# A change to a kernel

A Trainium2 kernel in raw Bass. Each change is traced through the code before it is run; then its result is given, and at the end why.

## The kernel

This version passes the check below. Parts that the changes do not touch are left out, as marked.

~~~python
from contextlib import ExitStack
import numpy as np
import concourse.bass as bass
from concourse import mybir
from concourse.alu_op_type import AluOpType as ALU
ACT = mybir.ActivationFunctionType
AX = mybir.AxisListType
F32 = mybir.dt.float32
F16 = mybir.dt.float16
BF16 = mybir.dt.bfloat16
I32 = mybir.dt.int32
U32 = mybir.dt.uint32
P = 128
def gnn_kernel(nc, x, src, dst, edges, w1, b1, w2, b2, wneighT, wselfT, bself, out):
    N, D = x.shape
    E, FE = edges.shape
    HID = w1.shape[1]
    DH = D // P
    HB = HID // P
    CH = 8
    GE = CH * P
    G = -(-E // GE)
    GF = G - 1
    REPEATED = GF * GE - (E - GE)
    G0 = min(G, P)
    G1 = G - G0
    T = 2 * (-(-N // (2 * P)))
    NP = T * P
    TF = N // P
    REST = N - TF * P
    TN = TF + 1
    U = T // 2
    WIN = 48
    NW = -(-N // WIN)
    SLOTS = 6
    PARTS = 3
# ... lines 37 to 54 stand in the diff
    CT = P // 2
    KEYS = 2 * TN
    SC = 8
    ST = CT // SC
    BC = SC // 2
    KB = 7
    PAUSES = 3, 6
    GB = 4
    DB = CB - GB
    DT = 2 * DB
    GT = TN - DT
    NK = DB // KB
    CYCLE = 6
    GW = 32
    GC = 10
    GR = 2 * (P // GW) * GC
    GHALF = GC * (P // GW) // 2
    BURSTS = 2 * GT
    KEY0 = U // 2 - 3
# ... lines 74 to 81 stand in the diff
    with ctx:
        def sb(name, shape, dt):
            return ctx.enter_context(nc.sbuf_tensor(name, shape, dt))
        def sem(name):
            return ctx.enter_context(nc.semaphore(name))
        def sems(name, n=2):
            return [sem(f"{name}{q}") for q in range(n)]
        table = nc.dram_tensor("h1_table", (NP, 2 * D), F16).ap()
        xr = sb("xr", [P, T, D], F32)
        hreg = sb("hreg", [P, T, D], F32)
        h0T = hreg[:, :, :].rearrange("p t (h n) -> p t h n", h=DH)
        htab = hreg[:, :, :].rearrange("p t d -> p (t d)").bitcast(F16).rearrange("p (t d) -> p t d", t=T)
        sumT = hreg[:, :, :].rearrange("p t d -> p (t d)").rearrange("p (h n) -> p h n", h=DH)
        areg = sb("areg", [P, NP], F32)
        acc = areg
        adj = areg[:, :].bitcast(BF16)[:, 0:2 * P * TN].rearrange("p (q n h) -> p q n h", q=2, n=P)
        rs1 = sb("rs1", [P, T], F32)
        nm1 = sb("nm1", [P, T], F32)
        cntN = sb("cntN", [P, T], F32)
        invT = sb("invT", [P, T], F32)
        wide = sb("wide", [P, 5 * HID + 2 * GB * SL + max(G * CH, GHALF * D - 5 * HID - 2 * GB * SL, 2 * KB * SL)], F32)
        relT = wide[:, 5 * HID + 2 * GB * SL:5 * HID + 2 * GB * SL + G * CH].rearrange("p (g c) -> p g c", c=CH)
        base = sb("base", [1, G], I32)
# ... lines 105 to 122 left out
        iota = sb("iota", [P, WIN], F32)
# ... lines 124 to 137 left out
        deg = sb("deg", [FE, NM], F32)
# ... lines 139 to 175 left out
        edg = space[:, 0:SLOTS * CH * FE].bitcast(F32).rearrange("p (q c f) -> p q c f", c=CH, f=FE)
        oneh = oreg[:, :, :].rearrange("p a b -> p (a b)")[:, 0:PARTS * CH * WIN].rearrange(
            "p (q c w) -> p q c w", q=PARTS, c=CH)
        oneh_top = oreg[:, :, :].rearrange("p a b -> p (a b)").bitcast(BF16)[:, 0:2 * PARTS * CH * WIN].rearrange(
            "p (q c w d) -> p q c w d", q=PARTS, c=CH, d=2)[:, :, :, :, 1]
        ones_top = ones[:, :].bitcast(BF16).rearrange("p (n d) -> p n d", d=2)[:, 0:FE, 1]
        relP = relT[:, :, :].rearrange("p g c -> p (g c)").bitcast(F16).rearrange("p (g c d) -> p g c d", g=G, d=2)
# ... lines 183 to 185 left out
        dstT0 = hids[:, :, :, :].rearrange("p a b n -> p (a b n)")[:, 0:G * CH].rearrange("p (g c) -> p g c", c=CH)
        rows = kreg[:, :, :, :].rearrange("p k b s -> p (k b s)").bitcast(F16)[:, 0:CH * 2 * D].rearrange(
            "p (c d) -> p c d", c=CH)
        srcT = kreg[:, :, :, :].rearrange("p k b s -> p (k b s)")[:, 2 * GE:2 * GE + G * CH].bitcast(U32).rearrange(
# ... lines 190 to 192 left out
        dstT1 = areg[:, 4 * GE:4 * GE + G * CH].rearrange("p (g c) -> p g c", c=CH)
        oneb = oreg[:, :, :].rearrange("p a b -> p (a b)").bitcast(BF16)[:, 0:CH * WIN].rearrange(
# ... lines 195 to 202 left out
        s_base = sem("s_base")
        s_x = sems("s_x_", XPARTS)
# ... lines 205 to 215 left out
        s_ln0 = sem("s_ln0")
# ... lines 217 to 220 left out
        s_edges = sems("s_edges_", SLOTS)
        s_oneh = sems("s_oneh_", SLOTS)
        s_esum = sems("s_esum_", SLOTS)
        s_added = sems("s_added_", SLOTS)
# ... lines 225 to 285 left out
        n_self = sem("n_self")
        n_stage = sem("n_stage")
        n_rows = sem("n_rows")
        n_oneb = sem("n_oneb")
        n_sum = sem("n_sum")
        n_group = sem("n_group")
        n_done = sem("n_done")
        n_sumc = sem("n_sumc")
        n_neighp = sem("n_neighp")
        n_res = sem("n_res")
        n_out = sem("n_out")
        def edge_rows(g):
            return edges[bass.ds(g * GE, GE), :].rearrange("(p c) f -> p (c f)", c=CH)
        last_edge_rows = edges[E - GE:E, :].rearrange("(p c) f -> p (c f)", c=CH)
        def in_windows(eng):
            eng.wait_ge(s_flag, 1)
            return eng.value_load(flag[0:1, 0:1], min_val=0, max_val=1) < 1
        def in_places(eng):
            eng.wait_ge(s_flag1, 1)
            return eng.value_load(flag[0:1, 1:2], min_val=0, max_val=1) < 1
        def nodes_of(part):
            return part * XL, (part + 1) * XL if part < XPARTS - 1 else T
# ... lines 308 to 314 stand in the diff
        def load_index_table(sp, into, done, v):
            sp.dma_start(into[0:G0, 0, :], v[0:G0 * GE].rearrange("(g j) -> g j", g=G0)).then_inc(done, 16)
            for lo, hi in ((0, EVEN), (EVEN, G1 - 1)):
                sp.dma_start(into[lo:hi, 1, :], v[(G0 + lo) * GE:(G0 + hi) * GE].rearrange("(g j) -> g j", g=hi - lo)
                             ).then_inc(done, 16)
            sp.dma_start(into[G1 - 1:G1, 1, :], v[E - GE:E].rearrange("(g j) -> g j", g=1)).then_inc(done, 16)
        def transpose_table(pe, into, tab, c):
            for b, m in ((0, G0), (1, G1)):
                ins = pe.transpose(into[:, b * P:b * P + m],
                                   tab[0:m, b, :].rearrange("g (p c) -> g c p", c=CH)[:, c, :], ident[0:m, 0:m])
            return ins
        def mask_repeated(pool, v):
            return pool.affine_select(out=v, in_=v, compare_op=ALU.is_ge, fill=-NOKEY * 8, base=-REPEATED,
                                      pattern=[[1, CH]] + [[0, 2]] * (len(v.shape) - 2), channel_multiplier=CH)
        def tile_pairs(v, g):
            return v[:, bass.ds(g, 1), :, :].rearrange("p a c d -> p (a c) d")
        def tile_of(v, t):
            return v[:, bass.ds(t, 1), :].rearrange("p a d -> p (a d)")
        block = ctx.enter_context(nc.Block())
        @block.sync
        def _(sp):
            load_index_table(sp, rawi, s_raw, dst)
            def load(i, q, rows_of=None):
                if later(i):
                    sp.wait_ge(s_esum[q], i)
                sp.dma_start(edg[:, q, :, :].rearrange("p c f -> p (c f)"),
                             edge_rows(SLOTS * i + q) if rows_of is None else rows_of).then_inc(s_edges[q], 16)
            for q in range(SLOTS):
                load(0, q)
            def load_x(part):
                t = part * XL
                sp.dma_start(xr[:, t:t + XL, :],
                             x[t * P:(t + XL) * P, :].rearrange("(t p) d -> p t d", p=P)).then_inc(s_x[part], 16)
                if part == XPARTS - 1:
                    sp.dma_start(xr[0:REST, TF, :], x[TF * P:N, :]).then_inc(s_x[part], 16)
            def load_weights():
                sp.dma_start(b2bc[:, :], b2.rearrange("(a n) -> a n", a=1).broadcast_to([P, D])).then_inc(s_w, 16)
                sp.dma_start(bsbc[:, :], bself.rearrange("(a n) -> a n", a=1).broadcast_to([P, D])).then_inc(s_w, 16)
                sp.dma_start(w1a[0:FE, :], w1[0:FE, :]).then_inc(s_w, 16)
                sp.dma_start(w1b[:, :, :], w1[FE:FE + D, :].rearrange("(h p) n -> p h n", p=P)).then_inc(s_w, 16)
                sp.dma_start(w2s[:, :, :], w2.rearrange("(h p) n -> p h n", p=P)).then_inc(s_w, 16)
                sp.dma_start(wns[:, :, :], wneighT.rearrange("(h p) n -> p h n", p=P)).then_inc(s_w, 16)
                sp.dma_start(wss[:, :, :], wselfT.rearrange("(h p) n -> p h n", p=P)).then_inc(s_w, 16)
                with nc.allow_non_contiguous_dma(reason="a bias on the partitions"):
                    sp.dma_start(b1T[:, :], b1.rearrange("(h p) -> p h", p=P)).then_inc(s_w, 16)
            sp.wait_ge(s_zero, 2)
            load_x(0)
            load_weights()
            for part in range(1, AHEAD):
                load_x(part)
            with sp.If(in_windows(sp)):
                def load_slots(i):
# ... lines 367 to 376 stand in the diff
            with sp.Else():
                for part in range(AHEAD, XPARTS):
                    load_x(part)
                def load_any(g, rows_of=None):
                    sp.wait_ge(a_group, g)
                    sp.dma_start(edg[:, 0, :, :].rearrange("p c f -> p (c f)"),
                                 edge_rows(g) if rows_of is None else rows_of).then_inc(a_edges, 16)
                loop(sp, load_any, 1, GF)
                load_any(GF, last_edge_rows)
            def store_h1(i, q):
                u = 2 * i + q
                sp.wait_ge(s_tab[q], i + 1)
                sp.dma_start(table[bass.ds(2 * u * P, 2 * P), :].rearrange("(t p) d -> p t d", p=P),
                             htab[:, bass.ds(2 * u, 2), :]).then_inc(n_table, 16)
            def store_two(i):
                store_h1(i, 0)
                store_h1(i, 1)
            loop(sp, store_two, 0, U // 2)
            store_h1(U // 2, 0)
            with sp.If(in_places(sp)):
                def result(t, m, q, n=P):
                    sp.wait_ge(s_res, m + 1)
# ... lines 399 to 403 left out
                loop(sp, cycle, 0, GT - 1)
# ... lines 405 to 408 left out
            with sp.Else():
# ... lines 410 to 415 left out
                loop(sp, any_result, 0, TF)
                any_result(TF, REST)
                sp.wait_ge(n_out, 16 * TN)
        @block.gpsimd
        def _(pool):
            pool.memset(xr[:, TF:T, :], 0.0).then_inc(s_zero, 1)
# ... lines 422 to 428 left out
            pool.iota(iota[:, :], pattern=[[1, WIN]], base=0, channel_multiplier=0,
# ... lines 430 to 432 left out
            pool.iota(limit[:, :], pattern=[[LIMIT[0] * P, 2]], base=LIMIT[1], channel_multiplier=LIMIT[0],
# ... lines 434 to 462 left out
            with pool.If(in_windows(pool)):
                pool.wait_ge(s_w, 8 * 16)
                loop(pool, add_b2, 0, U)
            with pool.Else():
# ... lines 467 to 469 left out
                loop(pool, add_b2, 0, U)
# ... lines 471 to 481 left out
            with pool.If(in_places(pool)):
                pool.wait_ge(n_table, 16 * U)
# ... lines 484 to 492 left out
            with pool.Else():
                pool.wait_ge(n_trc, 2 * CH)
                mask_repeated(pool, dstT1[:, GF, :]).then_inc(s_masked, 2)
                def any_group(n):
                    pool.wait_ge(n_table, 16 * U)
# ... lines 498 to 501 left out
                loop(pool, any_group, 1, G + 1)
        @block.scalar
        def _(act):
            for c in range(CH):
                act.wait_ge(s_idx_tr, c + 1)
                act.activation(relP[:, :, c, :], bank[c % 2][:, 0:G].unsqueeze(2).broadcast_to([P, G, 2]),
                               ACT.Copy).then_inc(s_idx_act, 1)
            unused = space[:, SLOTS * CH * FE:SLOTS * CH * FE + 8 * D].bitcast(F32).rearrange("p (q n) -> p q n", q=8)
            def passes(part):
                lo, hi = nodes_of(part)
                act.wait_ge(s_x[part], 32 if part == XPARTS - 1 else 16)
                for t in range(lo, hi):
                    if t % 8 == 0:
                        act.drain()
                    act.activation(unused[:, t % 8, :], xr[:, t, :], ACT.Copy, accum_out=ln0[:, 0, t:t + 1])
                act.drain()
                act.activation(ln0[:, 1, lo:hi], ln0[:, 0, lo:hi], ACT.Copy, scale=-1.0 / D)
                act.drain()
                for t in range(lo, hi):
                    if t % 8 == 0 and t > lo:
                        act.drain()
                    act.activation(unused[:, t % 8, :], xr[:, t, :], ACT.Square, bias=ln0[:, 1, t:t + 1], scale=1.0,
                                   accum_out=ln0[:, 2, t:t + 1])
            def roots(part):
                lo, hi = nodes_of(part)
                act.drain()
# ... lines 528 to 536 stand in the diff
                for k in range(2):
                    act.wait_ge(s_hidp[q], 2 * i + k + 1)
                    for b in range(2):
                        ins = act.activation(hids[:, q, 2 * k + b, :], bank[4 + k - 2 * q * own][:, b * NM:(b + 1) * NM],
                                             ACT.Relu, bias=b1T[:, 2 * k + b:2 * k + b + 1])
                    ins.then_inc(s_hids[q], 1)
            def sd_of(i, q):
                act.wait_ge(s_var1[q], i + 1)
                act.activation(sd[:, q, :], ve[:, q, :], ACT.Sqrt).then_inc(s_sd1[q], 1)
            def h1(i, q):
                u = 2 * i + q
                act.wait_ge(s_ln1[q], i + 1)
                act.activation(rs1[:, bass.ds(2 * u, 2)], rsq[:, q, :], ACT.Copy)
                act.activation(nm1[:, bass.ds(2 * u, 2)], nmq[:, q, :], ACT.Copy)
                if later(i):
                    act.wait_ge(s_tab[q], i)
                for t in range(2):
                    act.activation(hbuf[:, q, t, :], tile_of(xr, 2 * u + t),
                                   ACT.Relu, bias=nmq[:, q, t:t + 1], scale=rsq[:, q, t:t + 1])
                act.drain()
                act.activation(htab[:, bass.ds(2 * u, 2), 0:D], hbuf[:, q, :, :], ACT.Copy).then_inc(s_hi[q], 1)
            def h0(u):
                if later(u):
                    act.wait_ge(s_h0tr, u)
                for t in range(2):
                    act.activation(h0buf[:, t, :], tile_of(xr, 2 * u + t), ACT.Relu, bias=ln0[:, 5, bass.ds(2 * u + t, 1)],
                                   scale=ln0[:, 4, bass.ds(2 * u + t, 1)]).then_inc(s_h0, 1)
            def copy_h0(u):
                act.wait_ge(s_h0tr, u + 1)
                act.activation(h0T[:, bass.ds(2 * u, 2), :, :],
                               bank[3].rearrange("p (t h n) -> p t h n", t=2, h=DH), ACT.Copy).then_inc(s_h0T, 1)
# ... lines 568 to 613 stand in the diff
                    act.wait_ge(a_tr, c + 1)
                    act.activation(dstT0[:, :, c], bank[c % 2][:, 0:G], ACT.Copy).then_inc(a_trc, 1)
                def both_h0(u):
                    h0(u)
                    copy_h0(u)
                act.wait_ge(s_ln0, XPARTS)
                both_h0(0)
                loop(act, both_h0, 1, U)
                def any_layer0(i):
                    hidden(i, 0)
                    hidden(i, 1)
                    for q in range(2):
                        sd_of(i, q)
                    for q in range(2):
                        h1(i, q)
                any_layer0(0)
                loop(act, any_layer0, 1, BESIDE)
            def copy_keys(n):
                act.wait_ge(s_keytr, n + 1)
                act.activation(pairs16[:, 0, bass.ds(n * KB * P, KB * P), :],
                               bank16[:, 0:KB * P].unsqueeze(2).broadcast_to([P, KB * P, 2]), ACT.Copy).then_inc(s_keyT, 1)
            def copy_places(n):
                act.wait_ge(s_lotr, n + 1)
                act.activation(pairs16[:, 1, bass.ds(n * KB * P, KB * P), :],
                               bank16[:, 0:KB * P].unsqueeze(2).broadcast_to([P, KB * P, 2]), ACT.Copy).then_inc(s_loT, 1)
            def layer0(i, n=None):
# ... lines 640 to 643 left out
                for q in range(2):
                    sd_of(i, q)
                for q in range(2):
                    h1(i, q)
                if n is not None:
                    copy_places(n)
            layer0(BESIDE)
            layer0(BESIDE + 1)
            for n in range(2):
                layer0(KEY0 + n, n)
            hidden(U // 2 - 1, 0)
            hidden(U // 2 - 1, 1, own=1)
            copy_keys(2)
            for q in range(2):
                sd_of(U // 2 - 1, q)
            copy_places(2)
            hidden(U // 2, 0)
            def copy_counts(t, par, s):
                act.wait_ge(s_cplp, t * ST + s + 1)
                step = adj[:, par, :, :].rearrange("p n h -> p (n h)")[:, s * SC * KEYS:(s + 1) * SC * KEYS]
                act.activation(step.rearrange("p (a k) -> p a k", a=2),
# ... lines 665 to 675 left out
            for s in range(ST):
                if s < 2:
                    h1(U // 2 - 1, s)
                if s == 4:
                    sd_of(U // 2, 0)
                    h1(U // 2, 0)
                copy_counts(0, 0, s)
            act.wait_ge(s_tab[0], U // 2 + 1)
            act.wait_ge(s_tab[1], U // 2)
# ... lines 685 to 714 left out
            with act.Else():
                for c in range(CH):
                    for k in range(2):
                        act.wait_ge(n_tr, 2 * c + k + 1)
                        act.activation((dstT1, srcT)[k][:, :, c], bank[2 * k + c % 2][:, 0:G], ACT.Copy).then_inc(n_trc, 1)
# ... lines 720 to 729 left out
                loop(act, self_part, 1, TN)
# ... lines 731 to 735 left out
                loop(act, any_src, 1, G)
# ... lines 737 to 743 left out
                loop(act, copy_sums, 1, TN)
        @block.tensor
        def _(pe):
# ... lines 747 to 752 left out
            for b, m in ((0, G0), (1, G1)):
# ... lines 754 to 757 left out
            def h0tr(u):
                pe.wait_ge(s_h0, 2 * u + 2)
                if later(u):
                    pe.wait_ge(s_h0T, u)
                for t in range(2):
                    for h in range(DH):
                        ins = pe.transpose(bank[3][:, (t * DH + h) * P:(t * DH + h + 1) * P],
                                           h0buf[:, t, h * P:(h + 1) * P], ident[:, :])
                ins.then_inc(s_h0tr, 1)
            def edge_sums(into, q):
                k = q % PARTS
                for c in range(CH):
                    pe.matmul(into[0:FE, 0:WIN], edg[:, q, c, :], oneh[:, k, c, :], start=(c == 0), stop=(c == CH - 1))
                    ins = pe.matmul(into[FE:P, 0:WIN], ones_top, oneh_top[:, k, c, :], start=(c == 0),
# ... lines 772 to 814 left out
            parts = {3 * (n // 2) + n % 2: piece for n, piece in enumerate(pieces)}
            def counts_by_node(t0, t1):
                for t in range(t0, t1):
                    ins = pe.transpose(bank[3][:, t:t + 1], acc[FE:FE + 1, t * P:(t + 1) * P], ident[FE:FE + 1, FE:FE + 1])
                return ins
            def complete_counts():
                pe.wait_ge(s_h0T, U)
                for q in range(2):
                    pe.wait_ge(s_agg[q], BESIDE + 1)
                counts_by_node(0, 4 * (BESIDE + 1))
            with pe.If(in_windows(pe)):
                def halves(before, q):
                    both = [(g, c) for g, c in ((before, CH // 2), (q, 0)) if g is not None]
                    for c in range(CH // 2):
                        for g, c0 in both:
                            lo = FE * (g % 2)
                            pe.matmul(bank[g % PARTS][lo:lo + FE, 0:WIN], edg[:, g, c0 + c, :], oneh[:, g % PARTS, c0 + c, :],
                                      start=(c0 + c == 0), stop=(c0 + c == CH - 1))
                    for c in range(CH // 2):
                        for g, c0 in reversed(both):
                            lo = FE * (1 - g % 2)
                            ins = pe.matmul(bank[g % PARTS][lo:lo + FE, 0:WIN], ones_top, oneh_top[:, g % PARTS, c0 + c, :],
                                            start=(c0 + c == 0), stop=(c0 + c == CH - 1))
                    if before is not None:
                        ins.then_inc(s_esum[before], 1)
                def group(i, q):
                    pe.wait_ge(s_edges[q], 16 * (i + 1))
                    pe.wait_ge(s_oneh[q], i + 1)
                    if q >= PARTS:
                        pe.wait_ge(s_added[q - PARTS], i + 1)
                    elif later(i):
                        pe.wait_ge(s_added[q - PARTS], i)
# ... lines 847 to 876 stand in the diff
                    if c >= 2:
                        pe.wait_ge(a_trc, c - 1)
                    transpose_table(pe, bank[c % 2], raw, c).then_inc(a_tr, 1)
                pe.wait_ge(a_trc, CH)
                h0tr(0)
                loop(pe, h0tr, 1, U)
                def any_group(g):
                    with pe.Fori(0, NW) as w:
                        if later(g):
                            pe.wait_ge(a_edges, 16 * g)
                        else:
                            pe.wait_ge(s_edges[0], 16)
                        pe.wait_ge(a_oneh, g * NW + w + 1)
                        edge_sums(bank[0], 0).then_inc(a_sum, 1)
                any_group(0)
                loop(pe, any_group, 1, G)
                pe.wait_ge(s_w, 8 * 16)
                def any_layer0(i):
                    for part, *which in parts.values():
                        part(i, *which)
                any_layer0(0)
                loop(pe, any_layer0, 1, BESIDE)
                complete_counts()
            pe.wait_ge(s_acc, 1)
            counts_by_node(4 * (BESIDE + 1), T).then_inc(s_cntp, 1)
# ... lines 902 to 921 left out
            def inverses(i):
                if i == BESIDE + 1:
# ... lines 924 to 942 left out
            pe.wait_ge(s_hids[1], 2 * BESIDE)
            pe.wait_ge(s_h0T, U)
            layer0(BESIDE)
            layer0(BESIDE + 1)
            for n in range(3):
                layer0(KEY0 + n, n)
            def near_transposes():
                pe.wait_ge(s_x1[1], U // 2)
                pe.wait_ge(s_hids[0], 2 * (U // 2) + 2)
# ... lines 952 to 956 left out
            def count_noplace():
                pe.wait_ge(s_x1[0], U // 2 + 1)
# ... lines 959 to 1002 left out
            all_hidden(U // 2, 0)
            for s in range(ST):
                couples(0, s)
                if s == 1:
                    all_outer(U // 2, 0)
# ... lines 1008 to 1010 left out
            with pe.If(in_places(pe)):
                cut = [TN * s // ST for s in range(ST + 1)]
                def tile(i, c, first=False, last=False):
# ... lines 1014 to 1019 left out
                    for s in range(ST):
                        if not last:
                            couples(t + 1, s)
                        if first and s == 5:
                            pe.wait_ge(s_tab[1], U // 2)
                            pe.wait_ge(s_tab[0], U // 2 + 1)
# ... lines 1026 to 1053 left out
            with pe.Else():
# ... lines 1055 to 1077 left out
                loop(pe, self_part, 1, TN)
                pe.wait_ge(n_trc, 2 * CH)
                def any_sums(g):
                    with pe.Fori(0, NW) as w:
                        pe.wait_ge(n_rows, 16 * CH * (g + 1))
                        pe.wait_ge(n_oneb, g * NW + w + 1)
                        for h in range(DH):
                            for c in range(CH):
                                for k in range(2):
                                    ins = pe.matmul(bank[0][:, h * WIN:(h + 1) * WIN],
# ... lines 1088 to 1090 left out
                loop(pe, any_sums, 0, G)
# ... lines 1092 to 1100 left out
                loop(pe, neigh, 1, TN)
        @block.vector
        def _(dve):
            dve.wait_ge(s_raw, 4 * 16)
            for b, m in ((0, G0), (1, G1)):
                dve.tensor_copy(raw[0:m, b, :], rawi[0:m, b, :])
            dve.drain()
            for b, m in ((0, G0), (1, G1)):
# ... lines 1109 to 1112 left out
            for b, m in ((0, G0), (1, G1)):
# ... lines 1114 to 1117 left out
            dve.tensor_scalar(viol[:, 5:6], viol[:, 1:2], viol[:, 3:4], float(WIN - 1), ALU.max, ALU.subtract)
# ... lines 1119 to 1125 left out
            dve.tensor_copy(base[0:1, :], bank[6][0:1, 0:G]).then_inc(s_base, 1)
# ... lines 1127 to 1130 left out
            def layernorm0(part):
                lo, hi = nodes_of(part)
                dve.wait_ge(s_sd0, part + 1)
                dve.reciprocal(ln0[:, 4, lo:hi], ln0[:, 3, lo:hi])
                dve.drain()
                dve.tensor_tensor(ln0[:, 5, lo:hi], ln0[:, 4, lo:hi], ln0[:, 1, lo:hi], ALU.mult).then_inc(s_ln0, 1)
            def add_window(into, start, part):
                v = into[..., bass.ds(start, WIN)]
                return dve.tensor_tensor(v, v, part, ALU.add)
            def in_window(o, rel):
                return dve.tensor_tensor(o, iota[:, :].unsqueeze(1).broadcast_to([P, CH, WIN]),
                                         rel.unsqueeze(2).broadcast_to([P, CH, WIN]), ALU.is_equal)
            def inverse(i, q, half):
                v = deg[:, half * P:(half + 1) * P]
                dve.tensor_scalar(v, acc[FE:P, bass.ds((2 * i + q) * NM + half * P, P)], 1.0, None, ALU.max)
                dve.drain()
                dve.reciprocal(v, v)
            def mean_edges(i, q):
# ... lines 1149 to 1151 left out
                dve.tensor_tensor(aggn[0:FE, q, :], acc[0:FE, bass.ds((2 * i + q) * NM, NM)], deg[:, :],
                                  ALU.mult).then_inc(s_agg[q], 1)
            def add_x(i, q):
# ... lines 1155 to 1158 left out
            def stats(i, q):
# ... lines 1160 to 1163 left out
            def variance(i, q):
# ... lines 1165 to 1169 left out
            def x1_stats(i, q):
                add_x(i, q)
                stats(i, q)
                variance(i, q)
            def ln1(i, q):
                dve.wait_ge(s_sd1[q], i + 1)
                dve.reciprocal(sd[:, q, :], sd[:, q, :])
                dve.drain()
                dve.tensor_scalar(rsq[:, q, :], sd[:, q, :], SCALE, None, ALU.mult)
                dve.scalar_tensor_tensor(nmq[:, q, :], mv[:, q, :, 0], -SCALE, sd[:, q, :], ALU.mult,
                                         ALU.mult).then_inc(s_ln1[q], 1)
            def low_part(i, q):
                u = 2 * i + q
                dve.wait_ge(s_hi[q], i + 1)
                dve.tensor_tensor(htab[:, bass.ds(2 * u, 2), D:2 * D], hbuf[:, q, :, :], htab[:, bass.ds(2 * u, 2), 0:D],
                                  ALU.subtract).then_inc(s_tab[q], 1)
            def all_means(i, q):
                dve.drain()
                inverse(i, q, 0)
                inverse(i, q, 1)
                mean_edges(i, q)
# ... lines 1191 to 1198 left out
                dve.tensor_scalar(khi, frm, 7, None, ALU.arith_shift_right)
                dve.drain()
                dve.scalar_tensor_tensor(away, key, -1.0, key, ALU.add, ALU.mult)
                dve.scalar_tensor_tensor(lo16[n % 2], khi, -float(P), frm, ALU.mult, ALU.add)
                dve.scalar_tensor_tensor(key, key, float(TN), khi, ALU.mult, ALU.add)
                dve.drain()
                dve.tensor_scalar(away, away, 0.5, NOKEY, ALU.is_gt, ALU.mult)
                dve.drain()
                dve.tensor_reduce(noplace[:, bass.ds(n, 1)], away, AX.X, ALU.add)
                dve.scalar_tensor_tensor(key16[n % 2], key, NOKEY, away, ALU.min, ALU.max).then_inc(s_keys, 1)
            def mean_by(i, q):
                dve.wait_ge(s_invp, i - BESIDE)
                dve.wait_ge(s_hidp[q], 2 * i)
                dve.tensor_tensor(aggn[0:FE, q, :], acc[0:FE, (2 * i + q) * NM:(2 * i + q + 1) * NM],
                                  bank[0][0:FE, q * NM:(q + 1) * NM], ALU.mult).then_inc(s_agg[q], 1)
            def layer0(i, n=None, means=all_means):
                means(i + 1, 0)
                means(i + 1, 1)
                x1_stats(i, 0)
                x1_stats(i, 1)
                ln1(i, 0)
                ln1(i, 1)
                low_part(i, 0)
# ... lines 1222 to 1231 stand in the diff
                def prepare(i, q):
                    in_window(oneh[:, q % PARTS, :, :], tile_pairs(relP, SLOTS * i + q)[:, :, 0]).then_inc(s_oneh[q], 1)
                def start_of(i, q):
                    return dve.value_load(base[0:1, bass.ds(SLOTS * i + q, 1)], min_val=0, max_val=N - 1)
                def add(i, q, start=None):
                    if start is None:
                        start = start_of(i, q)
                    dve.wait_ge(s_esum[q], i + 1)
                    if q > 0:
                        dve.wait_ge(s_added[q - 1], i + 1)
                    elif later(i):
                        dve.wait_ge(s_added[SLOTS - 1], i)
                    sums = bank[q % PARTS][:, 0:WIN]
                    if q % 2 == 0:
                        add_window(acc[:, :], start, sums).then_inc(s_added[q], 1)
                    else:
                        add_window(acc[0:FE, :], start, sums[FE:P, :])
                        add_window(acc[FE:P, :], start, sums[0:FE, :]).then_inc(s_added[q], 1)
                def step(i, q, between=()):
                    prepare(i, q)
                    due = (i, q - LAG) if q >= LAG else (i - 1, q + SLOTS - LAG) if later(i) else None
                    start = due and start_of(*due)
                    for part, *which in between:
# ... lines 1255 to 1290 stand in the diff
                    layernorm0(part)
                dve.wait_ge(s_masked, 2)
                def any_group(g):
                    dve.memset(wstart[:, :], 0.0)
                    dve.drain()
                    with dve.Fori(0, NW) as w:
                        dve.tensor_scalar(relw[:, :], tile_of(dstT0, g), wstart[:, 0:1], None, ALU.subtract)
                        dve.drain()
                        dve.tensor_scalar(wstart[:, :], wstart[:, :], float(WIN), None, ALU.add)
                        in_window(oneh[:, 0, :, :], relw[:, :]).then_inc(a_oneh, 1)
                        dve.wait_ge(a_sum, g * NW + w + 1)
                        add_window(acc[:, :], w * WIN, bank[0][:, 0:WIN])
                        dve.drain()
                    dve.nop().then_inc(a_group, 1)
                any_group(0)
                loop(dve, any_group, 1, G)
                all_means(0, 0)
                all_means(0, 1)
                layer0(0)
                loop(dve, layer0, 1, BESIDE)
                dve.drain()
                dve.nop().then_inc(s_acc, 1)
            dve.wait_ge(s_cntp, 1)
# ... lines 1314 to 1338 left out
            layer0(BESIDE, means=mean_by)
            for n in range(NK):
                layer0(BESIDE + 1 + n, n, means=mean_by)
            def twice(n, k):
                return pairs16[:, k, bass.ds(n * SC, SC), :]
            def one_hots(t, s):
# ... lines 1345 to 1348 left out
                for o, k, size in ((onesrc, 1, P), (onekey, 0, KEYS)):
                    ins = dve.tensor_tensor(o[q].rearrange("p c (v d) -> p c v d", d=2),
                                            iota16[:, 0:size].rearrange("p (v d) -> p v d", d=2).unsqueeze(1)
                                            .broadcast_to([P, SC, size // 2, 2]),
                                            twice(n, k).unsqueeze(2).broadcast_to([P, SC, size // 2, 2]), ALU.is_equal)
# ... lines 1354 to 1379 left out
            last = U // 2
# ... lines 1381 to 1384 left out
            x1_stats(last - 1, 0)
            x1_stats(last - 1, 1)
            ln1(last - 1, 0)
            ln1(last - 1, 1)
# ... lines 1389 to 1391 left out
            low_part(last - 1, 0)
            one_hots(0, 3)
            x1_stats(last, 0)
            ln1(last, 0)
            one_hots(0, 4)
            low_part(last - 1, 1)
# ... lines 1398 to 1400 left out
            low_part(last, 0)
# ... lines 1402 to 1464 left out
            with dve.Else():
                dve.wait_ge(n_table, 16 * U)
# ... lines 1467 to 1469 left out
                for k in range(2):
                    for b, m in ((0, G0), (1, G1)):
# ... lines 1472 to 1480 left out
                loop(dve, self_add, 0, TN)
                dve.wait_ge(s_masked, 3)
                with dve.Fori(0, G) as g:
                    dve.memset(wstart[:, :], 0.0)
                    dve.drain()
                    with dve.Fori(0, NW) as w:
                        dve.tensor_scalar(relw[:, :], tile_of(dstT1, g), wstart[:, 0:1], None, ALU.subtract)
                        dve.drain()
                        dve.tensor_scalar(wstart[:, :], wstart[:, :], float(WIN), None, ALU.add)
                        in_window(oneb, relw[:, :]).then_inc(n_oneb, 1)
                        dve.wait_ge(n_sum, g * NW + w + 1)
                        add_window(sumT, w * WIN, bank[0][:, 0:DH * WIN].rearrange("p (h w) -> p h w", h=DH))
# ... lines 1493 to 1503 left out
                loop(dve, any_result, 1, TN)
# ... lines 1505 to 1507 left out
def kernel(**inputs):
# ... lines 1509 to 1514 left out
    for name in _INS:
# ... lines 1516 to 1518 left out
        args.append(nc.dram_tensor(f"in_{name}_dram", a.shape, _mybir.dt.from_np(a.dtype), kind="ExternalInput").ap())
# ... lines 1520 to 1524 left out
~~~

## The check

Each version is built for the chip and then run in the instruction-level simulator with its race detector on. The run must end, and the outputs must be finite and agree with the reference within bounds. A version can fail by a data race, a semaphore race, a deadlock, NaN or inf, wrong values, a read of memory that it has not written, or a refusal by the build. The simulator fills memory that was never written with NaN and refuses most reads of bytes that still belong to an earlier tile.

## Change 1, to the kernel above

~~~diff
--- before.py
+++ after.py
@@ -37,18 +37,18 @@
     FULL = G // SLOTS
     TAIL = G - FULL * SLOTS
     LAG = PARTS - 1
-    H0 = 2, 2 + U
-    XL = 8
+    EARLY = 3
+    XL = 6
     XPARTS = TF // XL
     SPAN = 4
-    READY = 15
+    READY = 21
     AHEAD = 2
     EVEN = 64
-    BODIES = (FULL - H0[0]) // SPAN
-    REMAIN = G - (H0[0] + BODIES * SPAN) * SLOTS
-    BESIDE = BODIES
-    NEED = -(-4 * P // (SPAN * SLOTS))
-    LIMIT = NEED, 4 * P - NEED * (SLOTS * H0[0] + READY - LAG)
+    BODIES = FULL // SPAN
+    REMAIN = G - BODIES * SPAN * SLOTS
+    BESIDE = BODIES - 1
+    NEED = -(-4 * P // (READY - LAG)) + 1
+    LIMIT = NEED, 0
     NM = 2 * P
     SL = P
     CB = NP // 2 // P
@@ -74,8 +74,8 @@
     NOKEY = 1024.0
     SCALE = 2048.0
     EPS = 1e-5
-    assert 0 < TAIL < SLOTS and G1 < P and FULL > H0[1] and U % SPAN == 1 and U % 2 == 1
-    assert TF % XL == 0 and XPARTS * SPAN == U - 1 and XL == 2 * SPAN and XPARTS == BODIES - 1 and FE == 64 and NP >= N + WIN
+    assert 0 < TAIL < SLOTS and G1 < P and BODIES * EARLY == U - 1 and U % 2 == 1
+    assert TF % XL == 0 and XL == 2 * EARLY and XPARTS == BODIES and 0 < REMAIN <= 2 * SLOTS and FE == 64 and NP >= N + WIN
     assert DT == CYCLE * GT and T == TN + 1 and DB % KB == 0 and CB == U and BC * KEYS <= 512
     assert KEY0 == BESIDE + 2 and NK == 3 and PAUSES[-1] == KB - 1 and E < 2 ** 24 and GR <= P and GB * GR <= 512
     ctx = ExitStack()
@@ -308,7 +308,7 @@
         def later(i):
             return not isinstance(i, int) or i > 0
         def group_at(k, j):
-            return H0[0] + SPAN * k + j // SLOTS, j % SLOTS
+            return SPAN * k + j // SLOTS, j % SLOTS
         def loop(eng, body, first, end, step=1):
             with eng.Fori(first, end, step) as i:
                 body(i)
@@ -367,10 +367,10 @@
                     for q in range(SLOTS):
                         load(i, q)
                 for part in range(AHEAD, XPARTS):
-                    for i in range(SPAN - 1):
-                        load_slots((SPAN - 1) * (part - AHEAD) + i + 1)
+                    for i in range(SPAN):
+                        load_slots(SPAN * (part - AHEAD) + i + 1)
                     load_x(part)
-                loop(sp, load_slots, (SPAN - 1) * (XPARTS - AHEAD) + 1, FULL)
+                loop(sp, load_slots, SPAN * (XPARTS - AHEAD) + 1, FULL)
                 for q in range(TAIL - 1):
                     load(FULL, q)
                 load(FULL, TAIL - 1, last_edge_rows)
@@ -528,9 +528,8 @@
                 act.activation(ln0[:, 3, lo:hi], ln0[:, 2, lo:hi], ACT.Sqrt, bias=epst[:, 0:1],
                                scale=1.0 / D).then_inc(s_sd0, 1)
             act.wait_ge(s_viol, 1)
-            for part in range(2):
-                passes(part)
-                roots(part)
+            passes(0)
+            roots(0)
             def hidden(i, q, own=0):
                 if later(i):
                     act.wait_ge(s_outp[q], i)
@@ -568,46 +567,36 @@
             with act.If(in_windows(act)):
                 def span(k):
                     begun, due = k >= 1, k >= 2
-                    us = [u for u in range(SPAN * k, SPAN * (k + 1)) if u < U]
-                    def to_transpose(n):
-                        if n < len(us):
-                            h0(us[n])
-                    def transposed(n):
-                        if n < len(us):
-                            copy_h0(us[n])
-                    if k < XPARTS:
-                        act.wait_ge(s_ln0, k + 1)
                     if due:
                         h1(k - 2, 0)
-                    to_transpose(0)
+                    act.wait_ge(s_ln0, k + 1)
+                    h0(EARLY * k)
                     if begun:
                         hidden(k - 1, 0)
                     if due:
                         sd_of(k - 2, 1)
-                    transposed(0)
-                    to_transpose(1)
-                    if due:
                         h1(k - 2, 1)
                     if begun:
                         hidden(k - 1, 1)
-                    transposed(1)
-                    to_transpose(2)
-                    if k + 2 < XPARTS:
-                        passes(k + 2)
-                    transposed(2)
-                    to_transpose(3)
-                    if k + 2 < XPARTS:
-                        roots(k + 2)
+                    copy_h0(EARLY * k)
+                    h0(EARLY * k + 1)
+                    copy_h0(EARLY * k + 1)
+                    h0(EARLY * k + 2)
+                    if k + 1 < XPARTS:
+                        passes(k + 1)
+                        roots(k + 1)
                     if begun:
                         sd_of(k - 1, 0)
-                    transposed(3)
-                for k in range(BODIES + 1):
+                    copy_h0(EARLY * k + 2)
+                for k in range(BODIES):
                     span(k)
-                h1(BODIES - 1, 0)
-                sd_of(BODIES - 1, 1)
-                h1(BODIES - 1, 1)
+                h0(EARLY * BODIES)
+                copy_h0(EARLY * BODIES)
+                h1(BESIDE - 1, 0)
+                sd_of(BESIDE - 1, 1)
+                h1(BESIDE - 1, 1)
             with act.Else():
-                for part in range(2, XPARTS):
+                for part in range(1, XPARTS):
                     passes(part)
                     roots(part)
                 for c in range(CH):
@@ -847,30 +836,26 @@
                     else:
                         pe.wait_ge(s_idx_act, CH)
                     halves((q - 1) % SLOTS if later(i) or q > 0 else None, q)
-                def groups(i):
-                    for q in range(SLOTS):
-                        group(i, q)
-                def span(k, i=None, pairs=SPAN, size=SPAN * SLOTS):
+                def span(k, i=None):
                     for j in range(SPAN * SLOTS):
-                        if j < size:
-                            group(*group_at(k, j))
-                        if j == size - 1 < SPAN * SLOTS - 1:
-                            halves(group_at(k, j)[1], None)
+                        group(*group_at(k, j))
                         if i is not None and j in parts:
                             part, *which = parts[j]
                             part(i, *which)
-                        if j % SLOTS == SLOTS - 1 and j // SLOTS < pairs:
-                            h0tr(SPAN * k + j // SLOTS)
-                        if j == 20 and size < SPAN * SLOTS:
-                            complete_counts()
-                groups(0)
-                loop(pe, groups, 1, H0[0])
+                        if j % SLOTS == SLOTS - 1 and j > SLOTS:
+                            h0tr(EARLY * k + j // SLOTS - 1)
+                def last_groups():
+                    for j in range(REMAIN):
+                        group(*group_at(BODIES, j))
+                        if j == SLOTS - 1:
+                            h0tr(EARLY * BODIES)
+                    halves(group_at(BODIES, REMAIN - 1)[1], None)
+                    complete_counts()
+                span(0)
                 pe.wait_ge(s_w, 8 * 16)
-                span(0)
                 span(1, 0)
-                loop(pe, lambda k: span(k, k - 1), 2, XPARTS)
-                span(XPARTS, XPARTS - 1, pairs=1)
-                span(BODIES, BODIES - 1, pairs=0, size=REMAIN)
+                loop(pe, lambda k: span(k, k - 1), 2, BODIES)
+                last_groups()
             with pe.Else():
                 pe.wait_ge(s_idx_act, CH)
                 for c in range(CH):
@@ -1222,10 +1207,10 @@
                 low_part(i, 1)
                 if n is not None:
                     keys(n)
-            parts = [(0, 2, ln1, 0), (1, 0, inverse, 0, 0), (3, 2, add_x, 1), (4, 2, low_part, 0), (5, 2, stats, 1),
-                     (7, 2, variance, 1), (8, 0, inverse, 0, 1), (9, 2, ln1, 1), (10, 0, mean_edges, 0),
-                     (12, 2, low_part, 1), (13, 0, inverse, 1, 0), (READY, 0, inverse, 1, 1),
-                     (READY + 1, 0, mean_edges, 1), (19, 1, add_x, 0), (20, 1, stats, 0), (22, 1, variance, 0)]
+            parts = [(1, 2, ln1, 0), (3, 2, add_x, 1), (4, 2, low_part, 0), (5, 2, stats, 1), (6, 2, variance, 1),
+                     (7, 0, inverse, 0, 0), (9, 2, ln1, 1), (12, 0, inverse, 0, 1), (13, 0, mean_edges, 0),
+                     (14, 2, low_part, 1), (16, 0, inverse, 1, 0), (18, 1, add_x, 0), (19, 1, stats, 0),
+                     (READY, 0, inverse, 1, 1), (READY + 1, 0, mean_edges, 1), (23, 1, variance, 0)]
             dve.wait_ge(s_const, 2)
             dve.wait_ge(s_masked, 1)
             with dve.If(in_windows(dve)):
@@ -1255,36 +1240,26 @@
                         part(*which)
                     if due:
                         add(*due, start)
-                def slots(i):
-                    for q in range(SLOTS):
-                        step(i, q)
-                dve.wait_ge(s_base, 1)
-                slots(0)
-                layernorm0(0)
-                for i in range(1, H0[0]):
-                    slots(i)
-                def span(k, size=SPAN * SLOTS):
+                def span(k):
                     for j in range(SPAN * SLOTS):
                         between = [(part, k - back, *which) for at, back, part, *which in parts if at == j and k >= back]
-                        if j == 6 and k + 1 < XPARTS:
-                            between.append((layernorm0, k + 1))
-                        if j < size:
-                            step(*group_at(k, j), between)
-                        else:
-                            for part, *which in between:
-                                part(*which)
+                        if j == (0 if k > 0 else 8):
+                            between.append((layernorm0, k))
+                        step(*group_at(k, j), between)
+                dve.wait_ge(s_base, 1)
                 for k in range(BODIES):
                     span(k)
-                span(BODIES, size=REMAIN)
+                for j in range(REMAIN):
+                    step(*group_at(BODIES, j))
                 for q in range(TAIL - LAG, TAIL):
                     add(FULL, q)
                 dve.drain()
                 dve.nop().then_inc(s_acc, 1)
-                ln1(BODIES - 1, 0)
-                low_part(BODIES - 1, 0)
-                x1_stats(BODIES - 1, 1)
-                ln1(BODIES - 1, 1)
-                low_part(BODIES - 1, 1)
+                ln1(BESIDE - 1, 0)
+                low_part(BESIDE - 1, 0)
+                x1_stats(BESIDE - 1, 1)
+                ln1(BESIDE - 1, 1)
+                low_part(BESIDE - 1, 1)
             with dve.Else():
                 dve.wait_ge(s_base, 1)
                 for part in range(XPARTS):
~~~

### Trace

1. Hunks in order.
   - Constants: XL 8→6, so XPARTS changes; READY 15→21; H0 removed and EARLY=3 added; BODIES, REMAIN, BESIDE, NEED and LIMIT redefined.
   - Asserts rewritten.
   - `group_at` loses its H0 offset.
   - sync: edge slots issued between `load_x` parts.
   - scalar: `passes(0)` alone first; span order, `h0`/`copy_h0` per span (h0buf, bank[3], s_h0, s_h0tr, s_h0T).
   - tensor: span begins at group 0; `last_groups` is new.
   - vector: `parts` positions move (acc, deg, aggn, sd); `layernorm0` joins the span; the tail loop changes.

2. Constants. `KEY0 == BESIDE + 2`, `NK == 3` and KB=7 give DB=21, DT=42, GT=7, TN=49, TF=48, T=50, U=25, BESIDE=7. The new XPARTS is 48//6=8, BODIES must be 8, and 8*3=24=U-1 holds. FULL//4=8, together with the old assertion's (FULL-2)//4=7, leaves FULL 32 or 33. REMAIN is G-192. N lies from 6145 to 6271.

3. Does the sync order starve a part? `load_x(2)` follows `load_slots(1..4)`; slot 4 needs s_esum 4, which is groups 0..23, and s_x[2] is first needed by `passes(2)` in scalar span 1. `load_x(7)` follows slot 24, that is groups up to 143, and is needed in span 6. The final loop starts at 25. The last part still waits 32 because two DMAs increment it. This closes.

4. Are h0 trips matched? In PE span k, `j % SLOTS == SLOTS - 1 and j > SLOTS` fires at j=11, 17, 23, giving u=3k, 3k+1, 3k+2. Scalar issues h0 and copy for exactly these. `h0(0)` needs s_ln0=1 from vector step 8 of span 0, which does not need PE's j=11. For k≥1, `layernorm0(k)` at j=0 needs `roots(k)`, issued in scalar span k-1 after `h0(3k-1)`, which waits only for PE's transpose at j=17 of that span. This closes.

5. The last transpose: `if j == SLOTS - 1: h0tr(EARLY * BODIES)` lies inside `range(REMAIN)`. With FULL=33, REMAIN is at least 7 and j=5 is reached. With FULL=32, REMAIN would be at most 5, u=24 would never be transposed, and `copy_h0(24)` would wait for s_h0tr 25 for ever. E is not printed, so this stays open. The assertion's upper bound `2 * SLOTS` fits REMAIN above 6, so FULL=33 is the likelier value, with G about 200 and roughly 33 edges per node.

6. Trip counts for layer 0. `hidden(k - 1, ...)` over k=1..7 covers 0..6. `h1(k - 2, ...)` covers 0..5, and the tail does 6. Vector parts with back 2 cover 0..5, the tail does 6; back 1 covers 0..6; `mean_edges` with back 0 covers 0..7, so s_agg reaches 8, which `complete_counts` asks (`BESIDE + 1`). Scalar's `h1(k-2,1)` needs ln1 at j=9 before `hidden(k-1,1)`, the same relation as before. No missing increment.

7. Are the node sums complete when `inverse` reads them? At step j the `between` work runs before `add(*due)`, so groups up to 24k+j-3 have been added. `LIMIT = NEED, 0`, with NEED=ceil(512/19)+1=28, appears to demand base[g] ≥ 28g. For k=0 the first unadded groups are:
   - j=7: g=5, 140 ≥ 128.
   - j=12: g=10, 280 ≥ 256.
   - j=16: g=14, 392 ≥ 384.
   - j=21: g=19, 532 ≥ 512.
   
   A middle trip has more margin (k=3, j=21: 28*91=2548 ≥ 2048). Values are complete in program order.

8. Completion, though, is another question: may the last issued add still be in flight? The new entry `(7, 0, inverse, 0, 0)` at k=0 follows this order:
   - step 6 ends with `add(0, 4)`: `add_window(acc[:, :], start, sums).then_inc(s_added[q], 1)`, preceded by a wait for s_added[3].
   - step 7 issues `prepare(0, 7 → 1, 1)`, which is in_window on oneh, then value_load of base.
   - then `inverse(0,0,0)`: `dve.tensor_scalar(v, acc[FE:P, bass.ds((2 * i + q) * NM + half * P, P)], ...)`, reading acc columns 0..127 on partitions 64..127.
   
   The wait for s_added[4] comes only in `add(0, 5)`, after inverse. Correction of the label above: group_at(0,7) is slot i=1, q=1.

9. Do the columns overlap? Group 4 starts at edge 4096. With about 33 edges per node its base is near 124, so its 48 columns are about 124..171, and acc[64:128, 124:128] is written by the add and read by inverse. Even the bound of step 7 allows base[4] down to 112. Only a density of 32 or less brings the base to about 128.

10. Is there any order between them? `inverse` drains only after its first read. `all_means`, by contrast, begins with `dve.drain()` before inverse, and consecutive adds wait on s_added though both are vector instructions. The Trainium skill's VectorE page says that the DRAIN between operations is not a data-visibility fence and that a same-engine read-after-write needs a semaphore. It also measured that one intervening operation hides the stale read on silicon; the `prepare` operation is such a one, so values may survive, but it is not a wait for a detector that goes by semaphores and drains.

11. Did the earlier positions meet this? There inverse(0,0,0) stood at j=1 of a span starting at group 12; the last added group was 10, base near 310, far from 0..127. The other new places: j=12 has last group 9, base near 280 against 256; j=16, group 13, near 403 against 384; j=21, group 18, near 559 against 512. No overlap there, and earlier adds are covered by the s_added chain. For k=1, j=7, group 28 starts near 869 against 640.

12. Other neighbours: stats at 5 and variance at 6 are closer, but `x1_stats` calls them back to back, so they carry their own order; inverse at READY and mean_edges one step later keep the `all_means` sequence.

13. Weighing: the unordered overlap on acc between group 4's add and `inverse(0,0,0)` occurs early in span 0, before any possible hang at u=24. The hang depends on G below 198. The forecast is a data race on acc, with deadlock as the alternative.

Verdict before the run: it fails with a data race (chance of passing: 27 in 100).

### Result

The version failed with a data race.

~~~text
RaceCondition: Single-core race (core 0)
READ(areg) without proper synchronization with prior op WRITE(areg) which is DVE instruction #32, but this READ is only synchronized with DVE instructions through #30.
Prior Instruction I-9790 : DVE TensorTensor out=[dt.float32@areg_set:R[DVE_tmp_9793][[6400, 128], [1, 48]]] in=[dt.float32@areg_set:R[DVE_tmp_9793][[6400, 128], [1, 48]], dt.float32@couples0_set+512:[[1024, 128], [1, 48]]] op=AluOpType.add  update:S[s_added_4]++1
Current Instruction I-9805 : DVE TensorScalarPtr out=[dt.float32@deg_set:[[256, 64], [1, 128]]] in=[dt.float32@areg_set+409600:[[6400, 64], [1, 128]], 1] op0=AluOpType.max reverse0=False op1=AluOpType.bypass reverse1=False apply_transpose=False is_tensor_scalar_addr=False is_scalar_tensor_tensor=False is_tensor_tensor_scan=False negate_second_output=False 
~~~

## Trying a fix

Trace step 8 found it: WRITE #32, I-9790 with `s_added_4`, is `add(0, 4)`; READ I-9805 at `areg_set+409600` (64 rows of 6400) is `inverse(0, 0, 0)`, ordered through #30 only. A drain before that read serves every call, whatever base is drawn.

~~~diff
--- before.py
+++ after.py
@@ -1128,4 +1128,5 @@
             def inverse(i, q, half):
                 v = deg[:, half * P:(half + 1) * P]
+                dve.drain()
                 dve.tensor_scalar(v, acc[FE:P, bass.ds((2 * i + q) * NM + half * P, P)], 1.0, None, ALU.max)
                 dve.drain()
~~~

The drain completes group 4's add before acc is read; the first missing group, 5, starts at column 140 or later by the bound, past 127. It also covers j=12, 16 and 21, where `28 * (j - 3)` falls short of the block's end. It adds no semaphore count and waits on no other engine. What could still show is a race at another moved part whose lines are left out, or a hang at u=24 if G is below 198. Chance of passing: 83 in 100.

The patched version passed the check.

The passing run confirms that the drain cures the fault for the check. The patched version was not run on a chip. The forecast's "140 or later by the bound" rests on the left-out comparison with `limit`, a guess. In `all_means`, which already begins with a drain, the added one is not needed; no hunk of the change is lost. Moving the entry at 7 to 8 would be another cure for this read, by the same guessed bound, and would leave the other three reads as they are.

## Why change 1 failed

The rule, from the message and from the `dve.drain()` that already stood inside `inverse`: a vector read needs a semaphore or a drain after an overlapping vector write.

Before the change the first `inverse` of span 0 could meet no overlap, by the likely meaning of `LIMIT` (its comparison is left out). That read followed group 10, and the old values 22 and -38 ask for a base of at least 22 × 10 - 38 = 182, above column 127. The old bound did not close the read at `READY`: it followed group 24, and 22 × 24 - 38 = 490 is below 512. By the estimate of about 31 nodes per group, the base there was far above that block.

A chip is probably unharmed (not run). The Trainium skill's VectorE page measured that one intervening vector instruction removes the stale read, and its held model delays a read starting in another quadrant.

On a chip. Only the checker objects to this; by the code and the pages no harm to the result on a chip follows (not run).

The trace in hindsight. The forecast before the first run was right, by the right cause. Step 8 decided it, with steps 9 and 10.

Guesses remained. Step 9 and step 11 used about 31 nodes per group, from an E that is not printed. The bound of step 7 does not close step 11's other places: 28 × 9 = 252 against 256, 28 × 13 = 364 against 384, 28 × 18 = 504 against 512. The drain in the patched version orders these reads too. Step 12 rested on left-out bodies of `stats` and `variance`. Step 10 left out the held model.

The deadlock doubt of step 5 is settled: the patched version keeps `last_groups` and its run ended, so `h0tr(24)` is reached.

To carry over. When a read of an accumulator is moved among windowed adds on the vector engine, count the last add covered by a wait or a drain, not the last add issued, and test the next window's lowest base against the columns read.
